# Retiming of the self-attention output evacuation on VectorE and of the hi/lo split that follows it

A Trainium2 kernel in raw Bass, reviewed for correctness before it was run.

## The reference

~~~python
import numpy as np
import jax
import jax.numpy as jnp
def _softmax(x, axis=-1):
    return jax.nn.softmax(x, axis=axis)
def _gelu(x):
    return jax.nn.gelu(x, approximate=True)
def _silu(x):
    return jax.nn.silu(x)
def _sigmoid(x):
    return jax.nn.sigmoid(x)
def _layernorm(x, axis=-1, eps=1e-05):
    m = jnp.mean(x, axis=axis, keepdims=True)
    v = jnp.var(x, axis=axis, keepdims=True)
    return (x - m) / jnp.sqrt(v + eps)
def _scatter_add(tgt, idx, src, axis=0):
    return tgt.at[idx].add(src)
def _segment_sum(src, seg, n):
    return jax.ops.segment_sum(src, seg, n)
kernel_name = 'mk_decoder_postln_d1_seqx_r4_07073d'
def setup_inputs(seed: int=0):
    np.random.seed(seed)
    _w = jnp.asarray
    def _rec_inputs():
        import jax
        import jax.numpy as jnp
        _rk = jax.random.key(seed)
        x = -7.109e-05 + 0.9999 * jax.random.normal(jax.random.fold_in(_rk, 1), (8, 256, 1024), jnp.float32)
        _lenS = 256 - jax.random.randint(jax.random.fold_in(_rk, 7), (8,), 0, max(1, 256 // 4) + 1, jnp.int32)
        _lenS2 = 256 - jax.random.randint(jax.random.fold_in(_rk, 8), (8,), 0, max(1, 256 // 4) + 1, jnp.int32)
        _ctx_4096P = jax.random.normal(jax.random.fold_in(_rk, 11), (8, 16, 1024), jnp.float32)
        _ctx_4096c = jax.random.dirichlet(jax.random.fold_in(_rk, 511), 0.3 * jnp.ones((16,), jnp.float32), (8, 256))
        _ctx_4096t = jnp.einsum('bsk,bkd->bsd', _ctx_4096c, _ctx_4096P)
        _ctx_4096t = _ctx_4096t * jax.lax.rsqrt(jnp.mean(jnp.square(_ctx_4096t)) + 1e-12) * 0.953939
        ctx_4096 = -2.6191e-05 + 0.999952 * (_ctx_4096t + 0.3 * jax.random.normal(jax.random.fold_in(_rk, 611), (8, 256, 1024), jnp.float32))
        return (x, ctx_4096)
    x, ctx_4096 = _rec_inputs()
    def _L0_attn_setup():
        import jax, jax.numpy as jnp
        import numpy as np
        N_HEADS = 32
        N_KV_HEADS = 8
        DIM = 1024
        HEAD_DIM = DIM // N_HEADS
        N_REP = N_HEADS // N_KV_HEADS
        ROPE_THETA = 10000.0
        def _apply_rope(x):
            seq = x.shape[2]
            hd = x.shape[-1]
            inv_freq = 1.0 / ROPE_THETA ** (jnp.arange(0, hd, 2, dtype=jnp.float32) / hd)
            angles = jnp.arange(seq, dtype=jnp.float32)[:, None] * inv_freq[None, :]
            cos = jnp.cos(angles)[None, None]
            sin = jnp.sin(angles)[None, None]
            x1 = x[..., 0::2]
            x2 = x[..., 1::2]
            r1 = x1 * cos - x2 * sin
            r2 = x1 * sin + x2 * cos
            return jnp.stack([r1, r2], axis=-1).reshape(x.shape)
        key = jax.random.key(seed)
        k1, k2, k3 = jax.random.split(key, 3)
        bs, seq = (1, 512)
        x = jax.random.normal(k1, (bs, seq, DIM), dtype=jnp.float32)
        w_qkv = jax.random.normal(k2, (DIM, HEAD_DIM * (N_HEADS + 2 * N_KV_HEADS)), dtype=jnp.float32) * 0.02
        w_o = jax.random.normal(k3, (N_HEADS * HEAD_DIM, DIM), dtype=jnp.float32) * 0.02
        return {'x': x, 'w_qkv': w_qkv, 'w_o': w_o}
    _L0_attn_all = _L0_attn_setup()
    _L0_attn_in = {k: v for k, v in _L0_attn_all.items() if k in ('w_qkv', 'w_o')}
    del _L0_attn_all
    def _L0_xattn_setup():
        import jax, jax.numpy as jnp
        import numpy as np
        TEXT_DIM = 1024
        FEATURE_DIM = 1024
        def _xavier_uniform(key, shape):
            fan_in, fan_out = (shape[1], shape[0])
            limit = float(np.sqrt(6.0 / (fan_in + fan_out)))
            return jax.random.uniform(key, shape, jnp.float32, -limit, limit)
        key = jax.random.key(seed)
        k1, k2, k3, k4 = jax.random.split(key, 4)
        text = jax.random.normal(k1, (8, 512, TEXT_DIM), jnp.float32)
        features = jax.random.normal(k2, (8, 144, FEATURE_DIM), jnp.float32)
        Wq = _xavier_uniform(k3, (FEATURE_DIM, TEXT_DIM))
        bq = jnp.zeros((FEATURE_DIM,), jnp.float32)
        Wk = _xavier_uniform(k4, (FEATURE_DIM, FEATURE_DIM))
        bk = jnp.zeros((FEATURE_DIM,), jnp.float32)
        return {'text': text, 'features': features, 'Wq': Wq, 'bq': bq, 'Wk': Wk, 'bk': bk}
    _L0_xattn_all = _L0_xattn_setup()
    _L0_xattn_in = {k: v for k, v in _L0_xattn_all.items() if k in ('Wq', 'bq', 'Wk', 'bk')}
    del _L0_xattn_all
    def _L0_ffn_setup():
        import jax, jax.numpy as jnp
        import numpy as np
        B_L, B_H = (4, 8)
        LIN_SLOPE, LIN_INTER, EST_T = (1.0, 0.0, 64.0)
        BATCH, SEQ, IN_F, OUT_F = (4, 512, 1024, 1024)
        MAX_BITS = 8
        def dequant_kbit(qweight, lut, bit):
            O, I32 = (qweight.shape[1], qweight.shape[2])
            shifts = jnp.arange(32, dtype=jnp.int32)
            idx = jnp.zeros((O, I32 * 32), dtype=jnp.int32)
            for p in range(bit):
                bits = (qweight[p][:, :, None] >> shifts & 1).reshape(O, I32 * 32)
                idx = idx | bits << p
            return jnp.take_along_axis(lut, idx, axis=1)
        key = jax.random.key(seed)
        k = jax.random.split(key, 5)
        x = jax.random.normal(k[0], (BATCH, SEQ, IN_F), dtype=jnp.float32)
        qweight = jax.random.randint(k[1], (MAX_BITS, OUT_F, IN_F // 32), 0, 2147483647, dtype=jnp.int32)
        lut4 = jax.random.normal(k[2], (OUT_F, 2 ** B_L), dtype=jnp.float32) * 0.02
        lut8 = jax.random.normal(k[3], (OUT_F, 2 ** B_H), dtype=jnp.float32) * 0.02
        bias = jax.random.normal(k[4], (OUT_F,), dtype=jnp.float32) * 0.01
        return {'x': x, 'qweight': qweight, 'lut4': lut4, 'lut8': lut8, 'bias': bias}
    _L0_ffn_all = _L0_ffn_setup()
    _L0_ffn_in = {k: v for k, v in _L0_ffn_all.items() if k in ('qweight', 'lut4', 'lut8', 'bias')}
    del _L0_ffn_all
    return {'x': x, 'ctx_4096': ctx_4096, 'L0_attn_w_qkv': _L0_attn_in['w_qkv'], 'L0_attn_w_o': _L0_attn_in['w_o'], 'L0_xattn_Wq': _L0_xattn_in['Wq'], 'L0_xattn_bq': _L0_xattn_in['bq'], 'L0_xattn_Wk': _L0_xattn_in['Wk'], 'L0_xattn_bk': _L0_xattn_in['bk'], 'L0_ffn_qweight': _L0_ffn_in['qweight'], 'L0_ffn_lut4': _L0_ffn_in['lut4'], 'L0_ffn_lut8': _L0_ffn_in['lut8'], 'L0_ffn_bias': _L0_ffn_in['bias']}
def reference(x, ctx_4096, L0_attn_w_qkv, L0_attn_w_o, L0_xattn_Wq, L0_xattn_bq, L0_xattn_Wk, L0_xattn_bk, L0_ffn_qweight, L0_ffn_lut4, L0_ffn_lut8, L0_ffn_bias):
    import jax
    import jax.numpy as jnp
    def _L0_attn_ref(x, w_qkv, w_o):
        import jax, jax.numpy as jnp
        import numpy as np
        N_HEADS = 32
        N_KV_HEADS = 8
        DIM = 1024
        HEAD_DIM = DIM // N_HEADS
        N_REP = N_HEADS // N_KV_HEADS
        ROPE_THETA = 10000.0
        def _apply_rope(x):
            seq = x.shape[2]
            hd = x.shape[-1]
            inv_freq = 1.0 / ROPE_THETA ** (jnp.arange(0, hd, 2, dtype=jnp.float32) / hd)
            angles = jnp.arange(seq, dtype=jnp.float32)[:, None] * inv_freq[None, :]
            cos = jnp.cos(angles)[None, None]
            sin = jnp.sin(angles)[None, None]
            x1 = x[..., 0::2]
            x2 = x[..., 1::2]
            r1 = x1 * cos - x2 * sin
            r2 = x1 * sin + x2 * cos
            return jnp.stack([r1, r2], axis=-1).reshape(x.shape)
        bs, seq, _ = x.shape
        qkv = x @ w_qkv
        q_sz = N_HEADS * HEAD_DIM
        kv_sz = N_KV_HEADS * HEAD_DIM
        xq = qkv[..., :q_sz].reshape(bs, seq, N_HEADS, HEAD_DIM).transpose(0, 2, 1, 3)
        xk = qkv[..., q_sz:q_sz + kv_sz].reshape(bs, seq, N_KV_HEADS, HEAD_DIM).transpose(0, 2, 1, 3)
        xv = qkv[..., q_sz + kv_sz:].reshape(bs, seq, N_KV_HEADS, HEAD_DIM).transpose(0, 2, 1, 3)
        xq = _apply_rope(xq)
        xk = _apply_rope(xk)
        keys = jnp.repeat(xk, N_REP, axis=1)
        values = jnp.repeat(xv, N_REP, axis=1)
        scale = 1.0 / jnp.sqrt(jnp.float32(HEAD_DIM))
        scores = jnp.einsum('bhsd,bhtd->bhst', xq, keys) * scale
        causal = jnp.tril(jnp.ones((seq, seq), dtype=bool))[None, None]
        scores = jnp.where(causal, scores, -jnp.inf)
        probs = jax.nn.softmax(scores, axis=-1)
        out = jnp.einsum('bhst,bhtd->bhsd', probs, values)
        out = out.transpose(0, 2, 1, 3).reshape(bs, seq, N_HEADS * HEAD_DIM)
        return out @ w_o
    def _L0_xattn_ref(text, features, Wq, bq, Wk, bk):
        import jax, jax.numpy as jnp
        import numpy as np
        TEXT_DIM = 1024
        FEATURE_DIM = 1024
        def _xavier_uniform(key, shape):
            fan_in, fan_out = (shape[1], shape[0])
            limit = float(np.sqrt(6.0 / (fan_in + fan_out)))
            return jax.random.uniform(key, shape, jnp.float32, -limit, limit)
        Q = jnp.einsum('btx,dx->btd', text, Wq) + bq
        K = jnp.einsum('bpx,dx->bpd', features, Wk) + bk
        scale = 1.0 / jnp.sqrt(jnp.asarray(K.shape[-1], K.dtype))
        scores = jnp.einsum('btd,bpd->btp', Q, K) * scale
        attn = jax.nn.softmax(scores, axis=-1)
        attended = jnp.einsum('btp,bpd->btd', attn, features)
        return attended
    def _L0_ffn_ref(x, qweight, lut4, lut8, bias):
        import jax, jax.numpy as jnp
        import numpy as np
        B_L, B_H = (4, 8)
        LIN_SLOPE, LIN_INTER, EST_T = (1.0, 0.0, 64.0)
        BATCH, SEQ, IN_F, OUT_F = (4, 512, 1024, 1024)
        MAX_BITS = 8
        def dequant_kbit(qweight, lut, bit):
            O, I32 = (qweight.shape[1], qweight.shape[2])
            shifts = jnp.arange(32, dtype=jnp.int32)
            idx = jnp.zeros((O, I32 * 32), dtype=jnp.int32)
            for p in range(bit):
                bits = (qweight[p][:, :, None] >> shifts & 1).reshape(O, I32 * 32)
                idx = idx | bits << p
            return jnp.take_along_axis(lut, idx, axis=1)
        e = jnp.linalg.norm(x, axis=-1) * LIN_SLOPE + LIN_INTER
        mask = e > EST_T
        w_l = dequant_kbit(qweight, lut4, B_L)
        w_h = dequant_kbit(qweight, lut8, B_H)
        y_l = jnp.einsum('bsi,oi->bso', x, w_l)
        y_h = jnp.einsum('bsi,oi->bso', x, w_h)
        y = jnp.where(mask[..., None], y_h, y_l) + bias
        return y
    x = _layernorm(x + _L0_attn_ref(x, L0_attn_w_qkv, L0_attn_w_o), axis=-1)
    x = _layernorm(x + _L0_xattn_ref(x, ctx_4096, L0_xattn_Wq, L0_xattn_bq, L0_xattn_Wk, L0_xattn_bk), axis=-1)
    x = _layernorm(x + _L0_ffn_ref(x, L0_ffn_qweight, L0_ffn_lut4, L0_ffn_lut8, L0_ffn_bias), axis=-1)
    return x
_drawn_inputs = setup_inputs
def setup_inputs(seed=0):
    import zlib
    import numpy as np
    out = dict(_drawn_inputs(seed))
    spreads = {'L0_xattn_bq': (0.0, 0.431), 'L0_xattn_bk': (0.0, 0.8)}
    factors = {'L0_ffn_bias': 6.777}
    for name, (base, spread) in spreads.items():
        noise = np.random.default_rng([zlib.crc32(name.encode()), seed]).standard_normal(out[name].shape)
        drawn = base * np.exp(spread * noise) if base else spread * noise
        out[name] = jnp.asarray(drawn.astype(out[name].dtype))
    for name, factor in factors.items():
        out[name] = (out[name] * factor).astype(out[name].dtype)
    return out
~~~

## The kernel before

This version passed the check below.

Parts that the change does not touch are left out, as marked.

~~~python
import math
from contextlib import ExitStack
import numpy as np
import concourse.bass as bass
from concourse import mybir
F32, F32R, I32 = mybir.dt.float32, mybir.dt.float32r, mybir.dt.int32
ALU, ACT, AX = mybir.AluOpType, mybir.ActivationFunctionType, mybir.AxisListType
P = 128
BATCH, SEQ, D = 8, 256, 1024
TOK = BATCH * SEQ
TILES = TOK // P
KT = D // P
HEADS, KVH, HD = 32, 8, 32
REP = HEADS // KVH
KCOLS = KVH * HD
QKV = HEADS * HD + 2 * KCOLS
ROPE = HEADS * HD + KCOLS
RB = ROPE // P
BANK = 512
SLOTS = 4
EPS = 1e-5
MASKED = -1e30
BITS, LEVELS = 4, 16
GROUP = 512
GT = GROUP // P
GROUPS = TOK // GROUP
PICKS = 15
ACC_USES = KT + 1 + 2 * GT
CROSS_SCALE = 1.0 / math.sqrt(D)
def rope_tables():
    inv = (np.float32(1.0) / np.float32(10000.0) ** (np.arange(0, HD, 2, dtype=np.float32) / np.float32(HD)))
    ang = np.arange(SEQ, dtype=np.float32)[:, None] * inv.astype(np.float32)[None, :]
    c, s = np.cos(ang).astype(np.float32), np.sin(ang).astype(np.float32)
    one = np.concatenate([np.repeat(c, 2, axis=1), -s, s], axis=1)
    return np.ascontiguousarray(np.stack([one, one * np.float32(1.0 / math.sqrt(HD))], axis=1).astype(np.float32))
def decoder_layer(nc, x, ctx_in, w_qkv, w_o, wq, bq, wk, bk, qweight, lut4, bias, rope, out):
    qk_scr = nc.dram_tensor("qk_scr", (2, ROPE, TOK), F32, kind="Internal").ap()
    v_scr = nc.dram_tensor("v_scr", (TOK, KCOLS), F32, kind="Internal").ap()
    x1_scr = nc.dram_tensor("x1_scr", (TOK, D), F32, kind="Internal").ap()
    x2_scr = nc.dram_tensor("x2_scr", (TOK, D), F32, kind="Internal").ap()
    f_scr = nc.dram_tensor("f_scr", (2, D, D), F32, kind="Internal").ap()
    xt, cx = x.rearrange("b s d -> (b s) d"), ctx_in.rearrange("b s d -> (b s) d")
    ot = out.rearrange("b s d -> (b s) d")
    top = ExitStack()
    with top:
        def area():
            stack = ExitStack()
            def sb(name, shape, dt=F32):
                return stack.enter_context(nc.sbuf_tensor(name, shape, dt))
            return stack, sb
        def parts(stack, name, shape):
            hi = stack.enter_context(nc.sbuf_tensor(f"{name}_hi", shape, F32R))
            with nc.sbuf_tensor(f"{name}_in", shape, F32) as whole:
                pass
            return hi, stack.enter_context(nc.sbuf_tensor(f"{name}_lo", shape, F32R)), whole
        def sem(name):
            return top.enter_context(nc.semaphore(name))
        def sems(name, n):
            return [sem(f"{name}{i}") for i in range(n)]
        bank = [top.enter_context(nc.psum_tensor(f"bank{i}", [P, BANK], F32)) for i in range(8)]
        def const(name, shape, dt=F32):
            return top.enter_context(nc.sbuf_tensor(name, shape, dt))
        ident = const("ident", [P, P])
        ident_r = const("ident_r", [P, P], F32R)
        mask_r = const("mask_r", [P, REP, P], F32R)
        ones_r = const("ones_r", [P, P], F32R)
        neg_half = const("neg_half", [P, 1])
        tab = const("tab", [P, 2, 2, 2 * HD])
        nmax, rsum, rinv = const("nmax", [P, 4, REP]), const("rsum", [P, 4, REP]), const("rinv", [P, 4, REP])
        st1, mv1, rs1 = const("st1", [P, 2, 2, 6]), const("mv1", [P, 2, 2]), const("rs1", [P, 2, 2])
        b_raw = const("b_raw", [P, 2, KT])
        b_hl = const("b_hl", [P, 2, KT, 2], F32R)
        b_prod, b_part = const("b_prod", [P, KT]), const("b_part", [P, 1])
        sel0 = const("sel0", [P, P])
        bA, cD = const("bA", [P, KT]), const("cD", [P, 1])
        u_col = const("u_col", [P, KT])
        u_pad = const("u_pad", [P, KT, P], F32R)
        a1, sb = area()
        w_hi, w_lo, w_in = parts(a1, "w", [P, KT, QKV])
        x_st = sb("x_st", [P, 2, D])
        qT_hi, qT_lo = sb("qT_hi", [P, RB, P], F32R), sb("qT_lo", [P, RB, P], F32R)
        pick = [sb("pick0", [P, D], I32), sb("pick1", [P, D], I32)]
        raw = sb("raw", [P, ROPE])
        planes = sb("planes", [P, BITS, D // 32], I32)
        lut = sb("lut", [P, LEVELS])
        lut_x = sb("lut_x", [P, LEVELS // 2], I32)
        sb("pad_w", [P, 4 * KT * D - 2 * KT * QKV - 4 * D - 2 * RB * P - ROPE - BITS * D // 32 - LEVELS - LEVELS // 2])
        for i in range(2):
            sb(f"pad_q3_{i}", [P, REP, SEQ]), sb(f"pad_k3_{i}", [P, SEQ]), sb(f"pad_v_{i}", [P, 2, HD])
        rot_c, rot_s = sb("rot_c", [P, ROPE]), sb("rot_s", [P, ROPE])
        sb("pad_slots", [P, 2 * (REP * SEQ + SEQ + 2 * HD) - 2 * ROPE])
        xT_hi, xT_lo = sb("xT_hi", [P, 2, KT, P], F32R), sb("xT_lo", [P, 2, KT, P], F32R)
        turned = sb("turned", [P, ROPE])
        v_st = sb("v_st", [P, 2, KCOLS])
        bits = sb("bits", [P, BITS, D], I32)
        pick += [sb("pick2", [P, D], I32), sb("pick3", [P, D], I32)]
        a1.close()
        f_out = [pick[i][:, :].bitcast(F32R) for i in (2, 3)]
        a2, sb = area()
        wo_hi, wo_lo, wo_in = parts(a2, "wo", [P, KT, D])
        wq_hi, wq_lo, wq_in = parts(a2, "wq", [P, KT, D])
        q3, k3, vv = [], [], []
        for i in range(SLOTS):
            q3.append(sb(f"q3_{i}", [96, REP, SEQ], F32R))
            k3.append(sb(f"k3_{i}", [96, SEQ], F32R))
            vv.append(sb(f"vv_{i}", [P, 2, HD]))
        prob = sb("prob", [P, 4, BANK])
        probT = sb("probT", [P, 4, BANK])
        att = sb("att", [P, KT, SEQ])
        att_hi, att_lo = sb("att_hi", [P, KT, SEQ], F32R), sb("att_lo", [P, KT, SEQ], F32R)
        y1 = sb("y1", [P, 2, D])
        a2.close()
        a3, sb = area()
        m_hi, m_lo = sb("m_hi", [P, KT, D], F32R), sb("m_lo", [P, KT, D], F32R)
        a3_wk = ExitStack()
        for name, shape in (("pad_wq", [P, 2, KT, D]), ("pad_ctx", [P, GT, D])):
            a3_wk.enter_context(nc.sbuf_tensor(name, shape, F32))
        wk_hi, wk_lo, wk_in = parts(a3_wk, "wk", [P, 2, KT, P])
        a3_wk.close()
        cT_hi, cT_lo = sb("cT_hi", [P, KT, GROUP], F32R), sb("cT_lo", [P, KT, GROUP], F32R)
        k_hi, k_lo = sb("k_hi", [P, KT, GROUP], F32R), sb("k_lo", [P, KT, GROUP], F32R)
        ctx_st = sb("ctx_st", [P, 2, GT, D])
        x1_st = sb("x1_st", [P, GT, D])
        x1T_hi, x1T_lo = sb("x1T_hi", [P, KT, P], F32R), sb("x1T_lo", [P, KT, P], F32R)
        d_hi, d_lo = sb("d_hi", [P, GROUP], F32R), sb("d_lo", [P, GROUP], F32R)
        pc, pcT = sb("pc", [P, 2, SEQ]), sb("pcT", [P, 2, 2, P])
        nm2, rs2, ri2 = sb("nm2", [P, GT, 2]), sb("rs2", [P, GT]), sb("ri2", [P, GT])
        st2, mv2, rv2 = sb("st2", [P, GT, 2, 6]), sb("mv2", [P, GT, 2]), sb("rv2", [P, GT, 2])
        a3.close()
        a5, sb = area()
        f_hi, f_lo = sb("f_hi", [P, KT, D], F32R), sb("f_lo", [P, KT, D], F32R)
        x2_st = sb("x2_st", [P, 2, D])
        x2b = sb("x2b", [P, 2, D])
        x2T_hi, x2T_lo = sb("x2T_hi", [P, 2, KT, P], F32R), sb("x2T_lo", [P, 2, KT, P], F32R)
        y3 = sb("y3", [P, 2, D])
        bias_bc = sb("bias_bc", [P, D])
        st3, mv3, rv3 = sb("st3", [P, 2, 2, 6]), sb("mv3", [P, 2, 2]), sb("rv3", [P, 2, 2])
        a5.close()
        consts_step, consts_done, tab_ld = sem("consts_step"), sem("consts_done"), sem("tab_ld")
        w_ld, x_ld = sems("w_ld", KT), sems("x_ld", 2)
        w_hi_ready, w_lo_ready = sem("w_hi_ready"), sem("w_lo_ready")
        xps_ready, xT_hi_ready, xT_lo_ready = sem("xps_ready"), sem("xT_hi_ready"), sem("xT_lo_ready")
        qkv_done, raw_ready, cos_done, sin_done, turned_ready = (
            sems("qkv_done", 3), sems("raw_ready", 3), sems("cos_done", 3), sems("sin_done", 3), sems("turned_ready", 3))
        qps_ready, qT_hi_ready, qT_lo_ready = sems("qps_ready", 3), sem("qT_hi_ready"), sem("qT_lo_ready")
        qhi_st, qlo_st, v_stored = sem("qhi_st"), sem("qlo_st"), sems("v_stored", 2)
        planes_ld, lut_ld, bits_ready, lutx_ready, pick_step = (
            sem("planes_ld"), sem("lut_ld"), sem("bits_ready"), sem("lutx_ready"), sem("pick_step"))
        fps_ready, f_hi_ready, f_lo_ready, f_stored = sem("fps_ready"), sem("f_hi_ready"), sem("f_lo_ready"), sem("f_stored")
        wo_ld, wo_hi_ready, wo_lo_ready = sem("wo_ld"), sem("wo_hi_ready"), sem("wo_lo_ready")
        wq_ld, wq_hi_ready, wq_lo_ready = sem("wq_ld"), sem("wq_hi_ready"), sem("wq_lo_ready")
        unit_ld, s_done, nmax_ready, exp_done, rinv_ready, prob_ready = (
            sems("unit_ld", SLOTS), sem("s_done"), sem("nmax_ready"), sem("exp_done"), sem("rinv_ready"), sem("prob_ready"))
        pT_done, pT_act, pT_dve, pv_done, att_ready, att_hi_ready, att_lo_ready = (
            sem("pT_done"), sem("pT_act"), sem("pT_dve"), sem("pv_done"), sem("att_ready"), sem("att_hi_ready"),
            sem("att_lo_ready"))
        wo_done, wo_pair, y1_part, y1_stats, y1_mv, y1_var, y1_rstd, y1_ready = (
            sem("wo_done"), sem("wo_pair"), sem("y1_part"), sem("y1_stats"), sem("y1_mv"), sem("y1_var"), sem("y1_rstd"), sem("y1_ready"))
        y1_ld, x1_stored = sems("y1_ld", 2), sems("x1_stored", 2)
        wk_ld, b_ld, wk_hi_ready, wk_lo_ready = sems("wk_ld", 2), sem("b_ld"), sem("wk_hi_ready"), sem("wk_lo_ready")
        sel0_ready, bhi_ready, blo_ready, bprod_ready, bpart_ready, bA_done, bA_ready, cps_done, cD_ready = (
            sem("sel0_ready"), sem("bhi_ready"), sem("blo_ready"), sem("bprod_ready"), sem("bpart_ready"), sem("bA_done"),
            sem("bA_ready"), sem("cps_done"), sem("cD_ready"))
        m_done, m_hi_ready, m_lo_ready, u_done, ucol_ready, uhi_ready, upad_ready = (
            sem("m_done"), sem("m_hi_ready"), sem("m_lo_ready"), sem("u_done"), sem("ucol_ready"), sem("uhi_ready"),
            sem("upad_ready"))
        ctx_ld, x1_ld = sems("ctx_ld", 2), sems("x1_ld", GT)
        cps_ready, cps_free, cT_hi_ready = sem("cps_ready"), sem("cps_free"), sem("cT_hi_ready")
        x1ps_ready, x1ps_free, x1T_hi_ready = sem("x1ps_ready"), sem("x1ps_free"), sem("x1T_hi_ready")
        acc_done, acc_free, k_hi_ready, d_hi_ready = sem("acc_done"), sem("acc_free"), sem("k_hi_ready"), sem("d_hi_ready")
        s2_main, s2_done, nmax2_raw, nmax2_ready, exp2_done, rinv2_ready, p2T_done, p2T_ready = (
            sem("s2_main"), sem("s2_done"), sem("nmax2_raw"), sem("nmax2_ready"), sem("exp2_done"), sem("rinv2_ready"),
            sem("p2T_done"), sem("p2T_ready"))
        y2_stats, y2_mv, y2_var, y2_rstd, y2_ready, x2_stored = (
            sem("y2_stats"), sem("y2_mv"), sem("y2_var"), sem("y2_rstd"), sem("y2_ready"), sems("x2_stored", GT))
        f_ld, bias_ld, x2_ld = sem("f_ld"), sem("bias_ld"), sems("x2_ld", 2)
        x2ps_ready, x2T_hi_ready, x2T_lo_ready, x2b_ready, ffn_done = (
            sem("x2ps_ready"), sem("x2T_hi_ready"), sem("x2T_lo_ready"), sem("x2b_ready"), sem("ffn_done"))
        y3_part, y3_stats, y3_mv, y3_var, y3_rstd, y3_ready, out_stored = (
            sem("y3_part"), sem("y3_stats"), sem("y3_mv"), sem("y3_var"), sem("y3_rstd"), sem("y3_ready"),
            sems("out_stored", 2))
        CHUNK_BANK = (bank[0], bank[1], bank[2])
        XPS = (bank[3], bank[4])
        QPS = (bank[5], bank[6], bank[7])
        QBLK = ((0, 4), (4, 8), (8, 10))
        PIECE = (((0, 256, 0), (256, 512, 1)), ((512, 1024, 1),), ((1024, 1280, 1),))
        SUB = 3 * KVH
        LAG = 3
        PV_LAG = LAG + 2
        OUT_LAG = PV_LAG + 0
        SBANK = (bank[0], bank[1], bank[2])
        TBANK = (bank[3], bank[4])
        OBANK = bank[5]
        WBANK = (bank[6], bank[7])
        WO_STEP = 2
        ADD_STEP = {13: (1, 0), 14: (1, 1), 20: (1, 2), 2: (2, 3)}
        RSTD_STEP = {14: (1, 0), 2: (2, 1)}
        NORM_STEP = {16: (1, 0), 4: (2, 1)}
        SPLIT_STEP = {22: (0, 0), 23: (0, 1), 1: (1, 2), 4: (1, 3)}
        Q_TAIL_STEP, F_TAIL_STEP = 2, 8
        WQ_STEP = 10
        def heads_of(pos):
            return (0, 1) if pos == 0 else (2, 3) if pos == 1 else (0, 1, 2, 3)
        def probT_used(b, k):
            return 2 * (KVH * b + k // 3) - (2 if k % 3 == 0 else 1)
        def keys_of(pos):
            return 2 * P if pos < 2 else P
        CPS, X1PS, ACC, SPS = (bank[0], bank[1]), (bank[2], bank[3]), (bank[4], bank[5]), (bank[6], bank[7])
        ROW_SUM = KT - 1
        def key_use(it):
            return it - 1 if it else ACC_USES - 3
        def att_use(t, half, last):
            return KT + 2 * t + half + (1 if t == GT - 1 and not last else 0)
        def use_of(g, i):
            return ACC_USES * g + i + 1
        def acc_bank(a, i):
            return ACC[use_of(a, i) % 2]
        X2PS, YPS = (bank[2], bank[3]), (bank[0], bank[1])
        block = top.enter_context(nc.Block())
        def wait(eng, s, value):
            if not (isinstance(value, int) and value <= 0):
                eng.wait_ge(s, value)
        def wait_alone(eng, s, value):
            wait(eng, s, value)
            eng.nop(nofuse=True)
        @block.sync
        def _(sp):
            def load_x(n, slot):
                sp.dma_start(x_st[:, slot, :], xt[bass.ds(n * P, P), :]).then_inc(x_ld[slot], 16)
            def load_planes(b):
                sp.dma_start(planes[:, :, :], qweight[0:BITS, bass.ds(b * P, P), :].rearrange("q o w -> o q w"))\
                  .then_inc(planes_ld, 16)
            def load_lut(b):
                sp.dma_start(lut[:, :], lut4[bass.ds(b * P, P), :]).then_inc(lut_ld, 16)
            load_x(0, 0)
            for kt in range(KT):
                rows = w_qkv[kt * P:(kt + 1) * P, :]
                sp.dma_start(w_in[:, kt, KCOLS:ROPE], rows[:, 0:HEADS * HD]).then_inc(w_ld[kt], 16)
                ends = w_in[:, kt, :].rearrange("p (s c) -> p s c", c=KCOLS)[:, 0:QKV // KCOLS:QKV // KCOLS - 1, :]
                sp.dma_start(ends, rows[:, HEADS * HD:QKV].rearrange("p (s c) -> p s c", c=KCOLS))\
                  .then_inc(w_ld[kt], 16)
                if kt == 1:
                    load_x(1, 1)
            sp.dma_start(tab[:, :, :, :], rope.rearrange("(j p) t c -> p j t c", p=P)).then_inc(tab_ld, 16)
            load_planes(0)
            load_lut(0)
            for i, v in enumerate((bq, bk)):
                with nc.allow_non_contiguous_dma(reason="two short vectors, once"):
                    sp.dma_start(b_raw[:, i, :], v.rearrange("(t p) -> p t", p=P)).then_inc(b_ld, 16)
            sp.wait_ge(xps_ready, 2)
            load_x(2, 0)
            def store_q(n):
                for i, (t, ready, count, stored) in enumerate(((qT_hi, qT_hi_ready, 3, qhi_st), (qT_lo, qT_lo_ready, 3, qlo_st))):
                    wait_alone(sp, ready, count * n + count)
                    sp.dma_start(qk_scr[i].rearrange("(c p) s -> p c s", p=P)[:, :, bass.ds(n * P, P)],
                                 t[:, :, :].bitcast(F32)).then_inc(stored, 16)
            def store_f(b):
                sp.wait_ge(f_lo_ready, 2 * b + 2)
                for i in range(2):
                    sp.dma_start(f_scr[i].rearrange("(k p) o -> p k o", p=P)[:, :, bass.ds(b * P, P)],
                                 f_out[i].bitcast(F32).rearrange("p (k o) -> p k o", o=P)).then_inc(f_stored, 16)
            def stage1_batch(b, ahead, first, last):
                for j in range(2):
                    n = 2 * b + j
                    if not (first and j == 0):
                        store_q(n - 1)
                    if j == 0 and not first:
                        store_f(b - 1)
                        sp.wait_ge(pick_step, PICKS * b)
                        load_lut(b)
                    if j == 1 and not last:
                        sp.wait_ge(bits_ready, b + 1)
                        load_planes(b + 1)
                    if ahead[j]:
                        sp.wait_ge(xps_ready, 2 * n + 4)
                        load_x(n + 3, 1 - j)
                    sp.wait_ge(raw_ready[2], n + 1)
                    sp.dma_start(v_scr[bass.ds(n * P, P), :], v_st[:, j, :]).then_inc(v_stored[j], 16)
            def load_unit(b, unit, free=True):
                slot, s = unit % SLOTS, bass.ds(b * SEQ, SEQ)
                if free:
                    sp.wait_ge(pv_done, 2 * (KVH * b + unit - SLOTS + 1))
                for part, (qp, kp) in enumerate(((0, 0), (0, 1), (1, 0))):
                    rows = slice(HD * part, HD * (part + 1))
                    sp.dma_start(q3[slot][rows, :, :].bitcast(F32),
                                 qk_scr[qp, KCOLS + P * unit:KCOLS + P * (unit + 1), s].rearrange("(h d) s -> d h s", d=HD))\
                      .then_inc(unit_ld[slot], 16)
                    sp.dma_start(k3[slot][rows, :].bitcast(F32), qk_scr[kp, HD * unit:HD * (unit + 1), s])\
                      .then_inc(unit_ld[slot], 16)
                sp.dma_start(vv[slot][:, :, :], v_scr[s, HD * unit:HD * (unit + 1)].rearrange("(t p) c -> p t c", p=P))\
                  .then_inc(unit_ld[slot], 16)
            stage1_batch(0, (True, True), True, False)
            with sp.Fori(1, BATCH - 2) as b:
                stage1_batch(b, (True, True), False, False)
            stage1_batch(BATCH - 2, (True, False), False, False)
            sp.wait_ge(qhi_st, 16 * (TILES - 3))
            sp.wait_ge(qlo_st, 16 * (TILES - 3))
            sp.wait_ge(v_stored[0], 16 * (BATCH - 1))
            sp.wait_ge(v_stored[1], 16 * (BATCH - 1))
            for unit in range(2):
                load_unit(0, unit, False)
            stage1_batch(BATCH - 1, (False, False), False, True)
            sp.wait_ge(turned_ready[2], TILES)
            for unit in range(2, SLOTS):
                load_unit(0, unit, False)
            store_q(TILES - 1)
            for kt in range(KT):
                sp.dma_start(wo_in[:, kt, :], w_o[kt * P:(kt + 1) * P, :]).then_inc(wo_ld, 16)
            def load_y1(b, st):
                if not isinstance(b, int) or b:
                    sp.wait_ge(x1_stored[st], 16 * b)
                sp.dma_start(y1[:, st, :], xt[bass.ds(b * SEQ + st * P, P), :]).then_inc(y1_ld[st], 16)
            def store_x1(b, st):
                sp.wait_ge(y1_ready, 2 * b + st + 1)
                sp.dma_start(x1_scr[bass.ds(b * SEQ + st * P, P), :], y1[:, st, :]).then_inc(x1_stored[st], 16)
            load_unit(0, 4)
            store_f(BATCH - 1)
            load_unit(0, 5)
            sp.wait_ge(f_stored, 32 * BATCH)
            sp.wait_ge(qhi_st, 16 * TILES)
            sp.wait_ge(qlo_st, 16 * TILES)
            for st in range(2):
                sp.wait_ge(v_stored[st], 16 * BATCH)
                load_y1(0, st)
            load_unit(0, 6)
            load_unit(0, 7)
            for dt in range(KT):
                sp.dma_start(wq_in[:, dt, :], wq[dt * P:(dt + 1) * P, :]).then_inc(wq_ld, 16)
                if dt % 4 == 3:
                    load_unit(1, dt // 4)
            def stage2_batch(b, age, last):
                load_unit(b, 2)
                load_unit(b, 3)
                if age >= 2:
                    store_x1(b - 2, 1)
                load_unit(b, 4)
                if age >= 2:
                    load_y1(b - 1, 1)
                for unit in range(5, KVH):
                    load_unit(b, unit)
                store_x1(b - 1, 0)
                if not last:
                    load_unit(b + 1, 0)
                load_y1(b, 0)
                if not last:
                    load_unit(b + 1, 1)
            stage2_batch(1, 1, False)
            with sp.Fori(2, BATCH - 1) as b:
                stage2_batch(b, 2, False)
            stage2_batch(BATCH - 1, 2, True)
            def load_wk(m):
                wait(sp, u_done, m - 1)
                sp.dma_start(wk_in[:, m % 2, :, :], wk[:, m * P:(m + 1) * P].rearrange("(t p) c -> p t c", p=P))\
                  .then_inc(wk_ld[m % 2], 16)
            def load_ctx(g, a):
                for t in range(GT):
                    sp.dma_start(ctx_st[:, a, t, :], cx[bass.ds(g * GROUP + t * P, P), :]).then_inc(ctx_ld[a], 16)
            def load_x1(g, t):
                if not isinstance(g, int) or g:
                    sp.wait_ge(x2_stored[t], 16 * g)
                sp.dma_start(x1_st[:, t, :], x1_scr[bass.ds(g * GROUP + t * P, P), :]).then_inc(x1_ld[t], 16)
            def store_x2(g, t):
                sp.wait_ge(y2_ready, GT * g + t + 1)
                sp.dma_start(x2_scr[bass.ds(g * GROUP + t * P, P), :], x1_st[:, t, :]).then_inc(x2_stored[t], 16)
            sp.wait_ge(pv_done, 2 * KVH * BATCH)
            load_wk(0)
            load_wk(1)
            load_ctx(0, 0)
            store_x1(BATCH - 2, 1)
            load_y1(BATCH - 1, 1)
            for st in range(2):
                store_x1(BATCH - 1, st)
            for st in range(2):
                sp.wait_ge(x1_stored[st], 16 * BATCH)
            for t in range(GT):
                load_x1(0, t)
            for m in range(2, KT):
                load_wk(m)
            sp.wait_ge(u_done, KT)
            load_ctx(1, 1)
            def stage4_group(g, a, last):
                if last:
                    sp.wait_ge(acc_done, use_of(g, key_use(KT - 1)) + 1)
                    for kt in range(KT):
                        for i, f in enumerate((f_hi, f_lo)):
                            sp.dma_start(f[:, kt, :].bitcast(F32), f_scr[i, kt * P:(kt + 1) * P, :]).then_inc(f_ld, 16)
                    sp.wait_ge(acc_done, use_of(g, ROW_SUM) + 1)
                    for n in range(2):
                        sp.dma_start(x2_st[:, n, :], x2_scr[n * P:(n + 1) * P, :]).then_inc(x2_ld[n], 16)
                for t in range(GT):
                    store_x2(g, t)
                    if last and t == 1:
                        sp.wait_ge(s2_done, GT * GROUPS)
                        sp.dma_start(bias_bc[:, :], bias.rearrange("(a n) -> a n", a=1).to_broadcast([P, D])).then_inc(bias_ld, 16)
                    if t and not last:
                        load_x1(g + 1, t - 1)
                if not last:
                    load_x1(g + 1, GT - 1)
            def next_ctx(g, a):
# ... lines 400 to 424 left out
        def _(pe):
# ... lines 426 to 545 left out
            WO = [(g, kt, ps) for kts in (range(KT - 2), range(KT - 2, KT)) for g in (0, 1) for kt in kts for ps in range(3)]
# ... lines 547 to 572 left out
            def stage2_batch(b, age):
                for k in range(SUB):
# ... lines 575 to 581 left out
                    if age or k >= LAG:
                        late(b, k - LAG, turn_probs)
                    if age or k >= PV_LAG:
                        late(b, k - PV_LAG, weighted)
            def late(b, k, what):
                what(b - 1, k + SUB) if k < 0 else what(b, k)
            stage2_batch(0, 0)
            stage2_batch(1, 1)
            with pe.Fori(2, BATCH) as b:
                stage2_batch(b, 2)
            for k in range(PV_LAG):
                if k < LAG:
                    late(BATCH, k - LAG, turn_probs)
                late(BATCH, k - PV_LAG, weighted)
                if k < WO_STEP:
                    project_step(BATCH, k, 2)
# ... lines 598 to 771 left out
        def _(act):
# ... lines 773 to 856 left out
            def stage2_batch(b, age):
                for k in range(SUB):
# ... lines 859 to 862 left out
                    else:
                        exponent(b, k)
                        late(b, k - LAG, probs_out)
                    if k in SPLIT_STEP and SPLIT_STEP[k][0] <= age:
                        att_high(b - SPLIT_STEP[k][0], SPLIT_STEP[k][1])
                    if age == 0 and k == Q_TAIL_STEP:
                        q_high(TILES - 1, 2)
# ... lines 870 to 978 left out
        def _(dve):
# ... lines 980 to 1011 left out
            A, B, C, T = pick
# ... lines 1013 to 1141 left out
            def stage2_batch(b, age):
                for k in range(SUB):
# ... lines 1144 to 1146 left out
                    if age or k >= LAG:
                        late(b, k - LAG, probs_out)
                    if k >= OUT_LAG:
                        out_unit(b, k - OUT_LAG, age > 0)
                    elif age:
                        out_unit(b - 1, k - OUT_LAG + SUB, False)
                    if k in SPLIT_STEP and SPLIT_STEP[k][0] <= age:
                        att_low(b - SPLIT_STEP[k][0], SPLIT_STEP[k][1])
                    if age == 0 and k == Q_TAIL_STEP:
                        q_low(TILES - 1, 2)
# ... lines 1157 to 1176 left out
            inverse(BATCH - 1, SUB - 1)
            for k in range(SUB, SUB + OUT_LAG):
                if k - LAG < SUB:
                    probs_out(BATCH - 1, k - LAG)
                out_unit(BATCH - 1, k - OUT_LAG, True)
            for pair in (2, 3):
                att_low(BATCH - 1, pair)
# ... lines 1184 to 1419 left out
def kernel(x, ctx_4096, L0_attn_w_qkv, L0_attn_w_o, L0_xattn_Wq, L0_xattn_bq, L0_xattn_Wk, L0_xattn_bk, L0_ffn_qweight,
# ... lines 1421 to 1428 left out
    aps = {name: nc.dram_tensor(name, a.shape, mybir.dt.from_np(a.dtype), kind="ExternalInput").ap()
           for name, a in arrays.items()}
    out = nc.dram_tensor("out", (BATCH, SEQ, D), F32, kind="ExternalOutput").ap()
# ... lines 1432 to 1435 left out
~~~

## The change

The change moves VectorE's `out_unit`, which takes finished attention outputs from `OBANK` to `att`, one pipeline step later than PE's `weighted`. VectorE then no longer has to reach the evacuation in the very step in which PE produces it. The split of the last pair of units into `att_hi` and `att_lo` moves from step 4 to step 5 of the next batch, so that it still follows the last evacuation.

~~~diff
--- before.py
+++ after.py
@@ -186,18 +186,18 @@
         PIECE = (((0, 256, 0), (256, 512, 1)), ((512, 1024, 1),), ((1024, 1280, 1),))
         SUB = 3 * KVH
         LAG = 3
         PV_LAG = LAG + 2
-        OUT_LAG = PV_LAG + 0
+        OUT_LAG = PV_LAG + 1
         SBANK = (bank[0], bank[1], bank[2])
         TBANK = (bank[3], bank[4])
         OBANK = bank[5]
         WBANK = (bank[6], bank[7])
         WO_STEP = 2
         ADD_STEP = {13: (1, 0), 14: (1, 1), 20: (1, 2), 2: (2, 3)}
         RSTD_STEP = {14: (1, 0), 2: (2, 1)}
         NORM_STEP = {16: (1, 0), 4: (2, 1)}
-        SPLIT_STEP = {22: (0, 0), 23: (0, 1), 1: (1, 2), 4: (1, 3)}
+        SPLIT_STEP = {22: (0, 0), 23: (0, 1), 1: (1, 2), 5: (1, 3)}
         Q_TAIL_STEP, F_TAIL_STEP = 2, 8
         WQ_STEP = 10
         def heads_of(pos):
             return (0, 1) if pos == 0 else (2, 3) if pos == 1 else (0, 1, 2, 3)
~~~

## The check

The check is the build for the chip, then a run in the instruction-level simulator with its race detector on. The run must end, and the outputs must be finite and agree with the reference within bounds. The ways it can end:

A. it passes
B. a data race: two accesses to the same memory (SBUF, PSUM or DRAM) that nothing orders, a PSUM bank conflict among them
C. a semaphore race: a wait that different increments can meet, or an increment or clear that is not ordered with a wait and can change what the wait sees
D. deadlock or hang: instructions wait on each other for ever, whether the build finds the cycle, the simulator stops, or the run times out
E. NaN or inf turns up in an output or on the way
F. wrong values: finite, but they differ from the reference by more than the check allows
G. a read of memory that was never written or still holds another tile's data, or an access out of bounds
H. the build refuses the kernel: no space, an operand or instruction that the hardware rules do not allow, or a check of the builder such as low-precision accumulation
I. the chip stops the program with an error

## The review, before the run

**What moves.** `OUT_LAG` goes from 5 to 6 and the split `(1, 3)` from step 4 to step 5. PE's order, SP's order and all the `ADD_STEP`, `RSTD_STEP` and `NORM_STEP` entries stay. `SUB` is 24.

**Coverage of the sub-steps.**
- For `k >= 6`, `out_unit(b, k - 6)` covers 0..17. In the next batch, k = 0..5 covers `out_unit(b - 1, 18..23)`.
- The tail `range(SUB, SUB + OUT_LAG)` is now 24..29 and covers 18..23 of the last batch. `probs_out` there still runs for 21..23, under `if k - LAG < SUB`.
- Batch 0 skips k < 6 because of `elif age`. Nothing is lost or doubled, so `att_ready` totals are unchanged.

**Splits against evacuations.** Pair i needs sub-steps up to 6i+5.
- Pair 0: sub-step 5 at step 11, split at 22.
- Pair 1: sub-step 11 at step 17, split at 23.
- Pair 2: sub-step 17 at step 23, split at step 1 of the next batch.
- Pair 3: sub-step 23 at step 5, split at step 5, where `out_unit` stands before `att_low` in the body. Leaving this one at 4 would have deadlocked; it was moved.

ACT's `att_high` uses the same table, so both engines move together.

**Projection.** There are 48 matmuls per token tile. `WO_STEP` and the add steps imply about four per step, starting at step 2. `WO` puts `kt` 6 and 7 last, at index 36, near step 11. Pair 3 is ready at step 5. Pair 2 is needed near step 5 and ready at step 1.

**`OBANK`, PE writes against VectorE reads.** This place deserves the least trust, because the body of `weighted` is not shown. The Trainium skill's PSUM page says that two engines in one bank and quadrant collide even at different columns. A wait on `att_ready` before PE writes again is therefore expected.
- If `weighted(j)` at PE step j+5 waits for `out_unit(j-1)`, that evacuation now sits in VectorE step j+5, one later than before.
- VectorE reaches it after `probs_out(j+2)`, which needs `turn_probs(j+2)`. PE issues that in step j+5 before `weighted(j)`, so there is no cycle, only a possible stall.
- `out_unit` itself needs `weighted` from PE step k-1, which is safer than before.
- The drain obeys the same order.

**`probT` reuse.** `probs_out(j)` overwrites the slot of j-4. When j-4 is position 0, the proof is the `pv_done` increment of position 1. VectorE can wait for it itself through `probT_used`. That helper sits in the common scope and gives exactly this count, so both copying engines very likely use it.

**`att` reuse.** `out_unit(b, 0)` now runs at step 6, after `att_low(b-1, 3)` at step 5. `att_low` must take `att_hi` from ACT, so ACT's read is ordered too.

Sub-step 18 now gets the flag `False` inside the loop, where it used to get `True`. Any wait lost there is covered. VectorE's add at step 13 waits for a projection that consumed pair 3 of the previous batch, so that pair's `att_low` has finished long before.

**Batch 0 overlays.** `att` lies over `turned`, `v_st` and the start of `bits`. Writing it later in program order keeps every earlier wait and adds more.

**`att_hi`/`att_lo` reuse.** PE finishes the older batch's projection at step 1. The pair 3 split at step 5 is later than before, and the order of pairs, hence the counts, is the same.

**SP.** Its waits use `pv_done`, `y1_ready` and `x1_stored`. `load_unit(b, 3)` needs `weighted(23)` at PE step 4 and is used at step 9. `NORM_STEP` 4 follows `out_unit(22)` in VectorE's step, which needs only PE step 3. No circle appears.

**Stage 3.** `load_wk` after the last `pv_done` lands on `prob` and `probT`, not on `att`. `x1_st` lies over `att` but is loaded only after all of `x1_stored`.

**Numerics, shapes, build.** The same instructions run with the same operands; only positions change. Tail indices are Python integers, so the `Fori` body stays valid.

Chances: A 0.86, B 0.06, C 0.01, D 0.05, E 0.003, F 0.01, G 0.004, H 0.002, I 0.001.

Forecast: A.

## The result

The version passed the check.

## An earlier try

An earlier version of this change deadlocked:

~~~text
DeadlockException: Deadlock detected!
simulate(): machine quiescent with 54 timeline(s) still parked — deadlock:
  core 0 I-2193: parked on DeviceAcquire { device: Engine { engine: PE, component: WAIT_STAGE }, role: OTHER, parts: DeviceParts { mask: 65535, mode: 0 } }
  core 0 I-2193: parked on SemWait { wait: SyncWait { sync_type: semaphore, id: 170, ant_name: Some("att_ready"), wait_mode: sem_ge_imm, wait_value: Some(8), wait_reg: None }, receive_overhead_ns: 29 }
  core 0 I-2194: parked on DeviceAcquire { device: Engine { engine: PE, component: WAIT_STAGE }, role: OTHER, parts: DeviceParts { mask: 65535, mode: 0 } }
  core 0 I-2195: parked on DeviceAcquire { device: Engine { engine: PE, component: WAIT_STAGE }, role: OTHER, parts: DeviceParts { mask: 65535, mode: 0 } }
  core 0 I-2196: parked on DeviceAcquire { device: Engine { engine: PE, component: WAIT_STAGE }, role: OTHER, parts: DeviceParts { mask: 65535, mode: 0 } }
  core 0 I-2197: parked on DeviceAcquire { device: Engine { engine: PE, component: WAIT_STAGE }, role: OTHER, parts: DeviceParts { mask: 65535, mode: 0 } }
[cut]
~~~

From that version to this one:

~~~diff
--- before.py
+++ after.py
@@ -190,19 +190,19 @@
         OUT_LAG = PV_LAG + 1
         SBANK = (bank[0], bank[1], bank[2])
         TBANK = (bank[3], bank[4])
         OBANK = bank[5]
         WBANK = (bank[6], bank[7])
         WO_STEP = 2
         ADD_STEP = {13: (1, 0), 14: (1, 1), 20: (1, 2), 2: (2, 3)}
         RSTD_STEP = {14: (1, 0), 2: (2, 1)}
         NORM_STEP = {16: (1, 0), 4: (2, 1)}
-        SPLIT_STEP = {22: (0, 0), 23: (0, 1), 1: (1, 2), 4: (1, 3)}
+        SPLIT_STEP = {22: (0, 0), 23: (0, 1), 1: (1, 2), 5: (1, 3)}
         Q_TAIL_STEP, F_TAIL_STEP = 2, 8
         WQ_STEP = 10
         def heads_of(pos):
             return (0, 1) if pos == 0 else (2, 3) if pos == 1 else (0, 1, 2, 3)
         def probT_used(b, k):
             return 2 * (KVH * b + k // 3) - (2 if k % 3 == 0 else 1)
         def keys_of(pos):
             return 2 * P if pos < 2 else P
         CPS, X1PS, ACC, SPS = (bank[0], bank[1]), (bank[2], bank[3]), (bank[4], bank[5]), (bank[6], bank[7])
~~~

## Which parts matter

Each of these was run through the same check:

- the change without its part at lines 190 to 190 (from `OUT_LAG = PV_LAG + 0`) of the kernel before: passed the check
- the change without its part at lines 199 to 199 (from `SPLIT_STEP = {22: (0, 0), 23: (0, 1), 1: (1, 2), 4: (1, 3)}`) of the kernel before: deadlocked ("DeadlockException: Deadlock detected! / simulate(): machine quiescent with 54 timeline(s) still parked — deadlock: /   core 0 I-2193: parked on DeviceAcquire { device: Engine { engine: PE, component: WAIT_STAGE }, role: OTHER, parts: DeviceParts { mask: 65535, mode: 0 } }")

## Why

**The split of the last pair.** This is the place the runs decide. A pair is two units, so six of the `SUB` = 24 sub-steps, and pair 3 is sub-steps 18 to 23. With `OUT_LAG` = 6, `elif age` gives `out_unit(b - 1, k - 6 + 24)`, so sub-step 23 is evacuated at k = 5 of the next batch. With the old lag of 5 it was at k = 4.

VectorE's order in the passing version, in batch b at step 5, is `probs_out(b, 2)`, `out_unit(b - 1, 23)`, then `att_low(b - 1, 3)`. The split stands behind the evacuation it depends on. ACT reads the same `SPLIT_STEP` table, so `att_high(b - 1, 3)` sits in step 5 too.

**The small slip.** The earlier try kept `4: (1, 3)` with the new lag. The first batch with age 1 is batch 1. There VectorE's order was:
- step 4: `out_unit(0, 22)`, then `att_low(0, 3)`;
- step 5: `out_unit(0, 23)`.

The waiter, `att_low(0, 3)`, stood one step before the holder, `out_unit(0, 23)`, on the same engine. The likely path runs through ACT: `att_low` waits for the high part, `att_high(0, 3)` waits for `att_ready`, and the last `att_ready` of batch 0 comes from the `out_unit` behind `att_low`. VectorE then never gets to it.

The log fits. PE's I-2193 is parked on `att_ready` with `wait_value: Some(8)`. If each of the `KVH` = 8 units raises `att_ready` once, 8 is the full count of batch 0, and its last unit ends in sub-step 23. PE would then be held up by the cycle without being part of it. The wait bodies are left out and the log is cut after PE's lines, so the ACT link and the one-per-unit rate are inferences.

**The two parts alone.** With only the split moved (lag 5, split at 5) the check passed: splitting this pair one step later did no harm in that run. With only the lag raised, it deadlocked with the same message as the earlier try. So for pair 3 the split must not stand before step `OUT_LAG - 1` of the next batch.

**The other pairs.** Their last sub-steps 5, 11 and 17 are evacuated at steps 11, 17 and 23, and split at 22, 23 and step 1 of the next batch. They had slack before and keep it.

**Coverage.** Inside a batch `out_unit` takes sub-steps 0 to 17, and steps 0 to 5 of the next batch take 18 to 23. The tail `range(SUB, SUB + OUT_LAG)` takes 18 to 23 of the last batch before `att_low` runs for pairs 2 and 3. Every evacuation happens once.

**Reuse of `att_hi` and `att_lo`.** The `WO` list has 48 entries per token tile, and the add steps suggest four per step from step 2. The older batch's projection then ends at step 1, and its pair 3 columns are rewritten at step 5. The new batch first needs `kt` 6 and 7 at entry 36, about step 11.

**`OBANK`.** PE runs `weighted(j)` at step j + 5 and VectorE now reads it at step j + 6, after `probs_out(j + 3)`. PE's `turn_probs` for a step stands before its `weighted`, so the printed order shows no circle. The race detector reported nothing on this bank. Which wait orders PE's next write after VectorE's read lies in lines left out.

**Not settled.** The exact waits inside `weighted`, `out_unit`, `att_high` and `att_low` are left out. So is what the third argument of `out_unit` does for sub-step 18, which now gets `False` inside the loop where it got `age > 0`. The pass shows only that neither went wrong. Whether the change saves time was not measured in any run shown.

## On a chip

The Trainium skill's VectorE page says a VectorE read of what VectorE has just written can be stale on silicon without a semaphore, and `out_unit(b - 1, 23)` and `att_low(b - 1, 3)` share a step, as they did before the change. The likely order through `att_ready` and ACT would cover this, but those waits lie in lines left out. No run on a chip is shown.

## The review in hindsight

The forecast was right. The step that decided it was the pair table: "Pair 3: sub-step 23 at step 5, split at step 5, where `out_unit` stands before `att_low` in the body." It worked out the step of the evacuation from the new lag, read the step of the split from `SPLIT_STEP`, and then looked at the order inside the shared step, which is the margin the change rests on. Its next sentence, "Leaving this one at 4 would have deadlocked; it was moved", is what the earlier try and the run without the split part show.

The review gave most doubt to `OBANK`, since the body of `weighted` is left out. That was a fair place for the remaining risk, and the pass agrees with its argument that the later read makes no circle; whether PE stalls is not shown. It did not spell out the route of the deadlock it named, but that needed lines it could not see.

## What to carry to other kernels

When one stage of a software pipeline is moved later, recompute for each consumer keyed to a fixed step where its last producer now lands, including the part that wraps into the next batch. If producer and consumer sit on the same in-order engine, the consumer must come after the producer in code order, and that order does not replace the semaphore wait the data needs; here one step too early deadlocked. Check that the slack of each consumer left in place covers the shift, as it did here; the one that stood in the same step as its producer must move too, and moving it alone passed the check here.
